# A change to a kernel

A Trainium2 kernel in Tile for eight cores. Each change is traced through the code before it is run; then its result is given, and at the end why.

## The inputs

The reference program's inputs, by name, type and shape, before any split over the cores:

~~~text
x: bfloat16 [8, 512, 32, 32]
L0_conv_gn_w: bfloat16 [512]
L0_conv_gn_b: bfloat16 [512]
L0_conv_qkv_w: bfloat16 [1536, 512]
L0_conv_qkv_b: bfloat16 [1536]
L0_conv_proj_w: bfloat16 [512, 512]
L0_conv_proj_b: bfloat16 [512]
L1_conv_gn_w: bfloat16 [512]
L1_conv_gn_b: bfloat16 [512]
L1_conv_wq: bfloat16 [512, 512]
L1_conv_bq: bfloat16 [512]
L1_conv_wk: bfloat16 [512, 512]
L1_conv_bk: bfloat16 [512]
L1_conv_wv: bfloat16 [512, 512]
L1_conv_bv: bfloat16 [512]
L1_conv_wp: bfloat16 [512, 512]
L1_conv_bp: bfloat16 [512]
~~~

## The kernel

This version passes the check below. Parts that the changes do not touch are left out, as marked.

~~~python
# ... lines 1 to 3 stand in the diff
import concourse.bass as bass
from concourse.replica_groups import get_cc_xor_peer_info
from concourse.kernels.custom_comms.mesh import tile_mesh_allgather_device
F32 = mybir.dt.float32
BF16 = mybir.dt.bfloat16
I32 = mybir.dt.int32
I16 = mybir.dt.int16
ALU = mybir.AluOpType
ACTF = mybir.ActivationFunctionType
AX = mybir.AxisListType
EN = mybir.EngineType
G8 = [list(range(8))]
# ... lines 16 to 18 left out
BLK = 256
NB = 4
BLOCKS = [256] * 4
SENDS = [(b, (c, c + 1)) for b in range(3) for c in (0, 2)] + [(3, (c,)) for c in range(4)]
UNITS = [(j, n0, w) for j in range(4) for n0, w in ((0, 384), (384, 384), (768, 256))]
# ... lines 24 to 31 left out
class Consts:
    pass
def setup_consts(tc, pool):
    nc = tc.nc
# ... lines 36 to 65 stand in the diff
    nc.gpsimd.memset(K.e0[0:1, :], 1.0)
def gather_stats(tc, sp, st, n, tag):
    allst = sp.tile([128, 8, 2 * n], F32, name=f"allst{tag}")
    tile_mesh_allgather_device(tc, allst[:], st[:], "R p f -> S p R f", replica_groups=G8)
    return allst
def quant_params(tc, K, sp, ps, allst, n, tag):
# ... lines 72 to 74 left out
    nc.vector.tensor_reduce(red[:], allst[:].rearrange("p r f -> p f r"), axis=AX.X, op=ALU.max)
    pt = ps.tile([128, 512], F32, name="pt", tag="ps")
    nc.tensor.transpose(pt[0:w, 0:128], red[:], K.idf)
    gm = sp.tile([w, 1], F32, name=f"gm{tag}")
    nc.vector.tensor_reduce(gm[:], pt[0:w, 0:128], axis=AX.X, op=ALU.max)
    yield
    gmb = sp.tile([w, 128], F32, name=f"gmb{tag}")
    nc.vector.tensor_scalar(gmb[:], K.onesf[0:w, :], gm[:, 0:1], None, op0=ALU.mult)
    pb = ps.tile([128, 512], F32, name="pb", tag="ps")
    if n == 2:
        rhs = K.sel[0:4, :]
    else:
        rhs = K.sel1[0:2, :]
# ... lines 88 to 168 left out
def body_safe(tc, ins, outs, K):
    safe = True
    nc = tc.nc
    PX = "s" if safe else "f"
    out = outs[0]
    PSUM = bass.MemoryType.PSUM
    big = tc.tile_pool(name=PX + "persist", bufs=1)
    with big as pp, tc.tile_pool(name=PX + "psc", bufs=2, space=PSUM) as psc, tc.tile_pool(
        name=PX + "ps", bufs=4, space=PSUM
    ) as ps:
        x1 = [pp.tile([128, 1024], F32, name=f"x1_{t}") for t in range(4)]
        fold = pp.tile([128, 8, 8, 64], BF16, name="fold")
# ... lines 181 to 184 left out
        with tc.tile_pool(name=PX + "p1", bufs=1) as p1:
# ... lines 186 to 189 left out
            wn = [p1.tile([128, 4, 512], BF16, name=f"wn{i}") for i in range(3)]
            wv_ = ins["L0_conv_qkv_w"].rearrange("(j h t c) k -> t h c j k", h=2, t=3, c=64)
            for i in range(3):
                for h2 in range(2):
                    eng = nc.scalar if i == 0 else nc.sync
# ... lines 195 to 209 left out
            for i, r in enumerate(rows):
                dst = vec[i * 4 : i * 4 + 4, :]
                if len(r.shape) == 3:
                    dst = dst.rearrange("p (h c) -> p h c", h=2)
# ... lines 214 to 221 left out
            w1q = p1.tile([128, 4, 512], BF16, name="w1q")
            nc.sync.dma_start(out=w1q[:], in_=ins["L1_conv_wq"].rearrange("(t p) c -> p t c", p=128))
            w1v = p1.tile([128, 4, 512], BF16, name="w1v")
            nc.sync.dma_start(out=w1v[:], in_=ins["L1_conv_wv"].rearrange("(t p) c -> p t c", p=128))
            w1k = p1.tile([128, 4, 64], BF16, name="w1k")
# ... lines 227 to 233 left out
            bvec = p1.tile([128, 8], BF16, name="bvec")
# ... lines 235 to 244 left out
            gsc, gbi = group_affine(tc, K, sm, ps, mv, gw, gb, "0")
# ... lines 246 to 253 left out
            wT = [p1.tile([128, 4, 512], BF16, name=f"wT{i}") for i in range(3)]
            pT = p1.tile([128, 4, 512], BF16, name="pT")
            def transpose_w(dst, src, k, eng):
                pw = ps.tile([128, 512], BF16, name="pw", tag="ps")
                for j in range(4):
                    nc.tensor.transpose(pw[:, j * 128 : (j + 1) * 128], src[:, j, k * 128 : (k + 1) * 128], K.idb[:])
                if eng == "act":
                    nc.scalar.copy(dst[:, k, :], pw[:])
                else:
                    nc.vector.tensor_copy(dst[:, k, :], pw[:])
# ... lines 264 to 266 left out
            raw = [[p1.tile([128, 1024], BF16, name=f"raw{i}_{j}") for j in range(4)] for i in range(2)]
            st = sm.tile([128, 4], F32, name="stqk")
            for i in range(2):
                mx = p1.tile([128, 1024], BF16, name=f"mx{i}")
                mn = p1.tile([128, 1024], BF16, name=f"mn{i}")
                cb = (cqb, ckb)[i]
# ... lines 273 to 304 left out
            vmx = p1.tile([128, 512], BF16, name="vmx")
            vmn = p1.tile([128, 512], BF16, name="vmn")
# ... lines 307 to 326 left out
            with tc.tile_pool(name=PX + "y", bufs=2) as yp:
# ... lines 328 to 354 left out
                w1pT = p1.tile([128, 4, 64], BF16, name="w1pT")
# ... lines 356 to 359 left out
                fmine = p1.tile([128, 8, 64], BF16, name="fmine")
                fbm = p1.tile([1, 2, 64], BF16, name="fbm")
                pf = ps.tile([128, 512], F32, name="pf", tag="ps")
# ... lines 363 to 374 left out
                pf2 = ps.tile([128, 512], F32, name="pf2", tag="ps")
# ... lines 376 to 389 left out
                fbp = p1.tile([128, 2, 64], BF16, name="fbp")
                fbg = p1.tile([128, 2, 8, 64], BF16, name="fbg")
# ... lines 392 to 409 left out
            with tc.tile_pool(name=PX + "att", bufs=2) as ap:
# ... lines 411 to 426 left out
                def scores_safe(u, c):
# ... lines 428 to 430 left out
                    h2, tt = divmod(c, 4)
# ... lines 432 to 455 left out
                def av_chunk(u, c):
                    j, n = divmod(u, 2)
                    h2, tt = divmod(c, 4)
                    hd = 2 * j + h2
                    if tt == 0:
                        av[u, h2] = ps.tile([128, 4, 65], F32, name="av", tag="ps")
# ... lines 462 to 514 left out
        with tc.tile_pool(name=PX + "l1", bufs=1) as lp, tc.tile_pool(name=PX + "l1b", bufs=2) as lb:
# ... lines 516 to 540 left out
            vp = lp.tile([128, 8, 512], BF16, name="vp")
# ... lines 542 to 556 left out
            P1 = {}
            rinv = {}
            fl = lp.tile([128, 2 * NB + 2], F32, name="fl")
            def l1_scores(b):
                P1[b] = lb.tile([128, 8, BLK], BF16, name="P1", tag="P1")
                n0 = b * BLK
# ... lines 563 to 576 left out
                else:
                    for nt in range(BLK // 128):
                        nn = n0 + nt * 128
# ... lines 580 to 603 left out
            def l1_out(b):
                n0 = b * BLK
                ri, f4 = rinv[b]
                pz = ps.tile([128, 512], F32, name="pz", tag="ps")
                nc.tensor.matmul(pz[:, 0:BLK], lhsT=K.onesb[:], rhs=f4[:, 0], start=True, stop=True)
                nc.vector.reciprocal(ri[:], pz[:, 0:BLK])
                ot = lb.tile([128, 4, BLK], BF16, name="ot", tag="ot")
                for cc2 in range(2):
                    po = ps.tile([128, 2, BLK], F32, name="po", tag="ps")
                    for c in range(2):
                        ct = cc2 * 2 + c
                        for m in range(8):
                            nc.tensor.matmul(
                                po[:, c, :], lhsT=vp[:, m, ct * 128 : (ct + 1) * 128], rhs=P1[b][:, m], start=m == 0, stop=m == 7
                            )
                    tmp = lb.tile([128, 2, BLK], F32, name="tmp", tag="tmp")
                    nc.vector.tensor_tensor(tmp[:], po[:], ri[:].unsqueeze(1).broadcast_to([128, 2, BLK]), op=ALU.mult)
                    for c in range(2):
                        ct = cc2 * 2 + c
                        nc.gpsimd.tensor_tensor(ot[:, ct], tmp[:, c], x1[ct][:, n0 : n0 + BLK], op=ALU.add)
                if not safe:
                    nc.vector.tensor_reduce(fl[:, 2 * b : 2 * b + 1], ri[:], axis=AX.X, op=ALU.max)
                    nc.vector.tensor_reduce(fl[:, 2 * b + 1 : 2 * b + 2], ri[:], axis=AX.X, op=ALU.min)
                return ot
            orr = out.rearrange("b c h w -> b c (h w)").rearrange("b (t p) n -> p b t n", p=128)
            if safe:
                for b in range(NB):
                    l1_scores(b)
                    ot = l1_out(b)
                    tile_mesh_allgather_device(tc, recv[b][:], ot[:], "R p t n -> S p R t n", replica_groups=G8)
                    for t in range(4):
                        nc.sync.dma_start(out=orr[:, :, t, b * BLK : (b + 1) * BLK], in_=recv[b][:, :, t, :])
def body_fast(tc, ins, outs, K):
    nc = tc.nc
    out = outs[0]
    PSUM = bass.MemoryType.PSUM
    with tc.manual_schedule(engines={EN.PE, EN.Activation, EN.DVE}), tc.tile_pool(name="persist", bufs=1) as pp, tc.tile_pool(
        name="psc", bufs=2, space=PSUM
    ) as psc:
        x1 = [pp.tile([128, 1024], F32, name=f"x1_{t}") for t in range(4)]
        fold = pp.tile([128, 8, 8, 64], BF16, name="fold")
        colsG = pp.tile([128, 8], F32, name="colsG")
        colsA = pp.tile([128, 8], F32, name="colsA")
        colsB = pp.tile([128, 24], F32, name="colsB")
        fcol = pp.tile([128, 8], F32, name="fcol")
        st2 = pp.tile([128, 3, 4, 2], F32, name="st2")
        rall = pp.tile([128, 64], F32, name="rall")
# ... lines 651 to 654 left out
        warm = pp.tile([128, 512], BF16, name="warm")
        nc.vector.memset(warm[:], 0.0)
        def warm_pe(n):
# ... lines 658 to 664 stand in the diff
            kp = [p1.tile([128, 1024], BF16, name=f"kp{hd}") for hd in range(8)]
            va = p1.tile([128, 8, 8, 65], BF16, name="va")
            pT = p1.tile([128, 4, 512], BF16, name="pT")
            fmine = p1.tile([128, 8, 64], BF16, name="fmine")
            fbp = p1.tile([128, 2, 64], BF16, name="fbp")
            fbg = p1.tile([128, 2, 8, 64], BF16, name="fbg")
            def quant1(y, src, inv, eng="dve"):
                if eng == "act":
                    nc.scalar.activation(y, src, ACTF.Copy, scale=inv)
                else:
# ... lines 675 to 681 stand in the diff
                    nc.sync.dma_start(out=xt[t][:], in_=xr[t * 128 : (t + 1) * 128, :])
                wn = [p0.tile([128, 4, 512], BF16, name=f"wn{i}") for i in range(3)]
                wv_ = ins["L0_conv_qkv_w"].rearrange("(j h t c) k -> t h c j k", h=2, t=3, c=64)
                vecG = p0.tile([8, 128], BF16, name="vecG")
                vecA = p0.tile([8, 128], BF16, name="vecA")
                vecB = p0.tile([24, 128], BF16, name="vecB")
                qb = ins["L0_conv_qkv_b"].rearrange("(j h t c) -> t j h c", h=2, t=3, c=64)
                def load_rows(dst, i, r):
                    d = dst[i * 4 : i * 4 + 4, :]
                    if len(r.shape) == 3:
                        d = d.rearrange("p (h c) -> p h c", h=2)
                    nc.gpsimd.dma_start(out=d, in_=r)
                def row4(name):
# ... lines 695 to 701 stand in the diff
                    ["L0_conv_proj_b", "L1_conv_gn_w", "L1_conv_gn_b", "L1_conv_bq", "L1_conv_bv", "L1_conv_bp"]
                ):
                    load_rows(vecB, i, row4(nm))
                vbc = p0.tile([128, 512], BF16, name="vbc")
                nc.gpsimd.dma_start(
                    out=vbc[:].rearrange("p (j h c) -> p (j h) c", h=2, c=64),
                    in_=qb[2].rearrange("j h c -> (j h) c").unsqueeze(0).broadcast_to([128, 8, 64]),
                )
# ... lines 710 to 715 stand in the diff
                nc.sync.dma_start(out=w1k[:], in_=ins["L1_conv_wk"].rearrange("(t p) c -> p t c", p=128))
                w1p = p0.tile([64, 512], BF16, name="w1p")
                nc.sync.dma_start(out=w1p[:], in_=ins["L1_conv_wp"][:, :])
                w1v = p0.tile([128, 4, 512], BF16, name="w1v")
                nc.sync.dma_start(out=w1v[:], in_=ins["L1_conv_wv"].rearrange("(t p) c -> p t c", p=128))
                pwn = p0.tile([128, 4, 512], BF16, name="pwn")
                nc.sync.dma_start(out=pwn[:], in_=ins["L0_conv_proj_w"].rearrange("(t p) c -> p t c", p=128))
                for hd in range(8):
                    z = 64 - (hd % 2) * 64
                    nc.gpsimd.memset(kp[hd][z : z + 64, :], 0.0)
# ... lines 726 to 739 stand in the diff
                    return pv
                mv = pp.tile([128, 4, 2], F32, name="mv")
                junk = p0.tile([128, 1024], BF16, name="junk0")
                for t in (0, 2, 3):
                    bs = p0.tile([128, 2, 6], F32, name=f"bs{t}")
# ... lines 745 to 747 left out
                    nc.vector.scalar_tensor_tensor(mv[:, t, 1:2], mv[:, t, 0:1], mv[:, t, 0:1], mv[:, t, 1:2], op0=ALU.mult, op1=ALU.add)
                nc.scalar.activation(junk[:], xt[1][:], ACTF.Identity, scale=1.0 / 1024.0, accum_out=mv[:, 1, 0:1])
                nc.scalar.activation(junk[:], xt[1][:], ACTF.Square, scale=1.0 / 32.0, accum_out=mv[:, 1, 1:2])
                warm_pe(12)
                pv = transpose_vec(vecG, 8)
                nc.scalar.copy(colsG[:], pv[:, 0:8])
                transpose_w(wT[1], wn[1], 0)
# ... lines 755 to 772 stand in the diff
                        nc.vector.tensor_tensor(mx[:, 0:w], mx[:, 0:w], mx[:, w : 2 * w], op=ALU.max)
                        nc.vector.tensor_tensor(mn[:, 0:w], mn[:, 0:w], mn[:, w : 2 * w], op=ALU.min)
                    nc.vector.tensor_reduce(cx, mx[:, 0:w], axis=AX.X, op=ALU.max)
                    nc.vector.tensor_reduce(cn, mn[:, 0:w], axis=AX.X, op=ALU.min, negate=True)
                def project_qk(i, between):
                    mx = p0.tile([128, 1024], BF16, name="mx", tag="mx")
# ... lines 779 to 786 stand in the diff
                                nc.tensor.matmul(
                                    pq[:, sl], lhsT=wT[i][:, k, j * 128 : (j + 1) * 128], rhs=h[k][:, sl], start=k == 0, stop=k == 3
                                )
                        nc.scalar.activation(r[:], pq[:], ACTF.Identity, bias=cb[:, j : j + 1])
# ... lines 791 to 793 left out
                        if j == 1:
                            nc.vector.tensor_tensor(mx[:], raw[i][0][:], r[:], op=ALU.max)
                            nc.vector.tensor_tensor(mn[:], raw[i][0][:], r[:], op=ALU.min)
                        else:
                            nc.vector.tensor_tensor(mx[:, 0:512], r[:, 0:512], r[:, 512:1024], op=ALU.max)
                            nc.vector.tensor_tensor(mn[:, 0:512], r[:, 0:512], r[:, 512:1024], op=ALU.min)
                        minmax_tree(mx, mn, 1024 if j == 1 else 512, stp[:, i, j - 1 : j], stp[:, 2 + i, j - 1 : j])
                vmx = p0.tile([128, 1024], BF16, name="vmx")
                vmn = p0.tile([128, 1024], BF16, name="vmn")
                vv = vraw[:].rearrange("p (a b) c -> p a (b c)", b=2)
                pqv = {}
                def project_v(s2, bias_on_pe, halves=(0, 1)):
                    if 0 in halves:
                        pqv[s2] = psc.tile([128, 1024], F32, name="pq", tag="sc")
                    pq = pqv[s2]
                    for b in halves:
                        s = 2 * s2 + b
                        sl = slice(b * 512, b * 512 + 512)
                        for k in range(4):
                            nc.tensor.matmul(
                                pq[:, sl], lhsT=h[k][:, s * 128 : (s + 1) * 128], rhs=wT[2][:, k, :], start=k == 0, stop=k == 3 and not bias_on_pe
                            )
                        if bias_on_pe:
                            nc.tensor.matmul(pq[:, sl], lhsT=K.e0[:], rhs=vbc[:], start=False, stop=True)
                    if 1 not in halves:
                        return
                    if bias_on_pe:
                        nc.scalar.copy(vv[:, s2], pq[:])
                    else:
                        nc.vector.tensor_tensor(
                            vv[:, s2].rearrange("p (b c) -> p b c", b=2),
                            pq[:].rearrange("p (b c) -> p b c", b=2),
                            vbc[:].unsqueeze(1).broadcast_to([128, 2, 512]),
                            op=ALU.add,
                        )
                def v_minmax(s2):
                    if s2 == 1:
                        nc.vector.tensor_tensor(vmx[:], vv[:, 0], vv[:, 1], op=ALU.max)
                        nc.vector.tensor_tensor(vmn[:], vv[:, 0], vv[:, 1], op=ALU.min)
                    else:
                        nc.vector.tensor_tensor(vmx[:], vmx[:], vv[:, s2], op=ALU.max)
                        nc.vector.tensor_tensor(vmn[:], vmn[:], vv[:, s2], op=ALU.min)
                project_qk(1, lambda j: transpose_w(wT[2], wn[2], j))
                pvb = transpose_vec(vecB, 24)
                nc.scalar.copy(colsB[:], pvb[:, 0:24])
                bvec = p0.tile([128, 8], BF16, name="bvec")
                nc.scalar.copy(bvec[:], pvb[:, 12:20])
                for t in range(4):
                    nc.gpsimd.tensor_scalar(x1[t][:], xt[t][:], cpb[:, t : t + 1], None, op0=ALU.add)
                for s2 in range(2):
                    project_v(s2, False)
                    transpose_w(wT[0], wn[0], 2 * s2)
                    transpose_w(wT[0], wn[0], 2 * s2 + 1)
                v_minmax(1)
                w1pT = p0.tile([128, 4, 64], BF16, name="w1pT")
                def more_transposes(j):
# ... lines 850 to 853 left out
                    if j == 2:
                        pp_ = ps.tile([128, 512], BF16, name="pp_", tag="ps")
                        for d in range(4):
                            nc.tensor.transpose(pp_[:, d * 64 : (d + 1) * 64], w1p[:, d * 128 : (d + 1) * 128], K.idb[0:64, 0:64])
                        nc.scalar.copy(w1pT[:].rearrange("p a b -> p (a b)"), pp_[:, 0:256])
                project_qk(0, more_transposes)
# ... lines 860 to 923 stand in the diff
                aT = {}
                def scores(i):
                    (j, n0, w), s = STEPS[i]
                    pq = psc.tile([128, 2, 512], F32, name="pq", tag="sc")
                    for h2 in range(2):
                        nc.tensor.matmul(
                            pq[:, h2, 0:w],
                            lhsT=kp[2 * j + h2][:, s * 128 : (s + 1) * 128],
                            rhs=q[j][:, n0 : n0 + w],
# ... lines 933 to 935 left out
                    PT[i] = rp.tile([128, 2, 384], BF16, name="PT", tag="PT")
                    nc.scalar.activation(PT[i][:, :, 0:w], pq[:, :, 0:w], ACTF.Exp, scale=ereg)
                def av_step(i):
                    (j, n0, w), s = STEPS[i]
                    u = i // 8
                    nt = w // 128
                    if s == 0:
                        av[u] = pav.tile([128, 6, 65], F32, name="av", tag="av")
                    for h2 in range(2):
                        for tt in range(nt):
                            nc.tensor.matmul(
                                av[u][:, tt * 2 + h2, :],
                                lhsT=PT[i][:, h2, tt * 128 : (tt + 1) * 128],
                                rhs=va[:, s, 2 * j + h2, :],
                                start=s == 0 and tt == 0 and h2 == 0,
# ... lines 951 to 953 left out
                    if s == 7:
                        asb[u] = ap.tile([128, 6, 64], BF16, name="asb", tag="asb")
                        m = 2 * nt
                        r0 = j * 16 + n0 // 64
                        rr = rall[:, r0 : r0 + m]
                        a = av[u]
                        nc.vector.reciprocal(rr, a[:, 0:m, 64])
                        nc.vector.tensor_tensor(asb[u][:, 0:m, :], a[:, 0:m, 0:64], rr.unsqueeze(2).broadcast_to([128, m, 64]), op=ALU.mult)
                def proj_t(u):
                    w = UNITS[u][2]
                    pt = pm.tile([128, 512], BF16, name="pta", tag="pm")
                    for tt in range(w // 128):
                        nc.tensor.transpose(
                            pt[:, tt * 128 : (tt + 1) * 128], asb[u][:, 2 * tt : 2 * tt + 2].rearrange("p h c -> p (h c)"), K.idb[:]
                        )
                    aT[u] = ap.tile([128, 384], BF16, name="aT", tag="aT")
                    nc.vector.tensor_scalar(aT[u][:, 0:w], pt[:, 0:w], sv[:, 0:1], None, op0=ALU.mult)
                def proj_o(u, o):
                    j, n0, w = UNITS[u]
                    pj = pm.tile([128, 512], F32, name="pj", tag="pm")
                    nc.tensor.matmul(pj[:, 0:w], lhsT=pT[:, j, o * 128 : (o + 1) * 128], rhs=aT[u][:, 0:w], start=True, stop=True)
                    xs = x1[o][:, n0 : n0 + w]
                    if j < 3:
                        nc.vector.tensor_tensor(xs, pj[:, 0:w], xs, op=ALU.add)
                    else:
                        nc.vector.scalar_tensor_tensor(xs, pj[:, 0:w], 1.0, xs, op0=ALU.mult, op1=ALU.add, accum_out=st2[:, u - 9, o, 0:1])
                def squares(u, o):
                    j, n0, w = UNITS[u]
                    jk = ap.tile([128, 384], BF16, name="junk", tag="junk")
                    nc.scalar.activation(jk[:, 0:w], x1[o][:, n0 : n0 + w], ACTF.Square, accum_out=st2[:, u - 9, o, 1:2])
                def v_quant(s2):
                    yv = ap.tile([128, 1024], I16, name="yv", tag="yv")
                    quant1(yv[:], vv[:, s2], iv[:, 0:1])
                    quant2(
                        va[:, 2 * s2 : 2 * s2 + 2, :, 0:64].rearrange("p a h c -> p (a h) c"),
# ... lines 989 to 994 stand in the diff
                        for c in range(4):
                            nc.tensor.matmul(
                                pc[:, kind * 4 + c : kind * 4 + c + 1],
                                lhsT=fbg[0:1, kind, 2 * c : 2 * c + 2, :].rearrange("p r f -> p (r f)"),
# ... lines 999 to 1004 left out
                class TagPool:
                    def tile(self, *a, **k):
                        k["tag"] = "pm"
                        return pm.tile(*a, **k)
                qv = quant_params(tc, K, pp, TagPool(), allv, 1, "v")
                nav = 0
                todo = {}
# ... lines 1012 to 1028 stand in the diff
                        if nav % 8 == 0:
                            u = nav // 8 - 1
                            todo[i + 2] = ("t", u)
                            for o in range(4):
# ... lines 1033 to 1045 left out
                warm_pe(3)
                proj_t(11)
                warm_pe(2)
# ... lines 1049 to 1051 left out
        with tc.tile_pool(name="l1", bufs=1) as lp, tc.tile_pool(name="l1b", bufs=2) as lb, tc.tile_pool(
            name="ps1", bufs=4, space=PSUM
        ) as ps:
            warm_pe(4)
            ga = group_affine_fast(
# ... lines 1057 to 1065 left out
            for n in range(2):
                sl = slice(n * 512, n * 512 + 512)
# ... lines 1068 to 1088 left out
            vp = lp.tile([128, 8, 512], BF16, name="vp")
# ... lines 1090 to 1104 left out
            P1 = {}
            F4 = {}
            fl = lp.tile([128, 2 * NB + 2], F32, name="fl")
            MB = max(BLOCKS)
            def l1_scores(b):
                w = BLOCKS[b]
                n0 = starts[b]
                P1[b] = lb.tile([128, 8, MB], BF16, name="P1", tag="P1")
                per = min(1024 // w, 8)
                for mq in range(8 // per):
                    pq = psc.tile([128, 1024], F32, name="pq", tag="sc")
                    pqv = pq[:, 0 : per * w].rearrange("p (m w) -> p m w", w=w)
                    for mm in range(per):
                        m = mq * per + mm
                        for k in range(4):
                            nc.tensor.matmul(
                                pqv[:, mm, :],
                                lhsT=h1[k][:, m * 128 : (m + 1) * 128],
                                rhs=g[k][:, n0 : n0 + w],
# ... lines 1124 to 1126 left out
                    nc.scalar.activation(P1[b][:, mq * per : mq * per + per, 0:w], pqv, ACTF.Exp, scale=SC1)
                f4 = lb.tile([128, 4, MB], BF16, name="f4", tag="f4")
                F4[b] = f4
                nc.vector.tensor_tensor(f4[:, :, 0:w], P1[b][:, 0:4, 0:w], P1[b][:, 4:8, 0:w], op=ALU.add)
                nc.vector.tensor_tensor(f4[:, 0:2, 0:w], f4[:, 0:2, 0:w], f4[:, 2:4, 0:w], op=ALU.add)
                nc.vector.tensor_tensor(f4[:, 0, 0:w], f4[:, 0, 0:w], f4[:, 1, 0:w], op=ALU.add)
            def l1_norm(b):
                w = BLOCKS[b]
                pz = ps.tile([128, 512], F32, name="pz", tag="ps")
                nc.tensor.matmul(pz[:, 0:w], lhsT=K.onesb[:], rhs=F4[b][:, 0, 0:w], start=True, stop=True)
                ri = lb.tile([128, MB], F32, name="rinv", tag="rinv")
                nc.scalar.activation(ri[:, 0:w], pz[:, 0:w], ACTF.Ln)
# ... lines 1139 to 1165 stand in the diff
            with tc.collective(replica_groups=G8, shared_outs=[r[:] for r in recv] + [gall[:]], sems=len(SENDS) + 1) as cc:
                cc.wait_entry_barrier(synchronizes=[r[:] for r in recv])
                def send(i, ot):
                    b, cts = SENDS[i]
                    w = BLOCKS[b]
                    n0 = starts[b]
                    c0, c1 = cts[0], cts[-1] + 1
                    for arm in tc.SwitchCoreId([EN.Pool, EN.SP], n=512):
                        r = arm.logical % 8
                        if r:
                            p = get_cc_xor_peer_info(arm.logical, r, node_id_4=arm.node_id_4)
                            cc.remote_dma(
                                recv[i][:, r],
                                ot[:],
                                remote_sem=cc.sems[i],
                                pid=p.peer_pid,
                                routing_id=p.peer_routing_id,
                                dma_engine_mask=p.peer_dma_mask,
                            )
                        else:
                            inc = sum(
                                bin(get_cc_xor_peer_info(arm.logical + z, z, node_id_4=arm.node_id_4).peer_dma_mask).count("1")
                                for z in range(1, 8)
                            )
                            nc.sync.dma_start(out=orr[:, 0, c0:c1, n0 : n0 + w], in_=ot[:])
                            cc.wait_inc(cc.sems[i], inc, acquire=[recv[i][:]])
                            for c in range(c0, c1):
# ... lines 1193 to 1199 stand in the diff
                    nc.vector.tensor_reduce(fl[:, 2 * b + 1 : 2 * b + 2], RI[b][:, 0:w], axis=AX.X, op=ALU.min)
                l1_v(0)
                l1_scores(0)
                for m in range(1, 8):
                    l1_v(m)
                out_part(0)
                l1_scores(1)
                out_part(1)
                window(0)
                out_part(2)
                l1_scores(2)
                out_part(3)
                window(1)
                out_part(4)
# ... lines 1214 to 1231 stand in the diff
            nc.tensor.matmul(pfl[0:1, 0:8], lhsT=K.onesf[:, 0:1], rhs=gall[:].rearrange("p r f -> p (r f)"), start=True, stop=True)
            fsum = lp.tile([1, 1], F32, name="fsum")
            nc.vector.tensor_reduce(fsum[:], pfl[0:1, 0:8], axis=AX.X, op=ALU.add)
            flag = pp.tile([1, 1], I32, name="flag")
# ... lines 1236 to 1238 left out
def kernel(tc, ins, outs):
    with tc.tile_pool(name="consts", bufs=1) as cp:
        K = setup_consts(tc, cp)
# ... lines 1242 to 1244 left out
~~~

## The check

Each version is built for the chip and then run in the instruction-level simulator with its race detector on. The run must end, and the outputs must be finite and agree with the reference within bounds. A version can fail by a data race, a semaphore race, a deadlock, NaN or inf, wrong values, a read of memory that it has not written, or a refusal by the build. The simulator fills memory that was never written with NaN and refuses most reads of bytes that still belong to an earlier tile. Tile gives a tile its slot at its first write; tiles of one tag take their slots in the order in which the code first writes them, while other ready work may be reordered; a deadlock over slots is found when the kernel is built.

## Change 1, to the kernel above

~~~diff
--- before.py
+++ after.py
@@ -1,3 +1,4 @@
+import contextlib
 import ml_dtypes
 import numpy as np
 from concourse import mybir
@@ -36,30 +37,30 @@
     K = Consts()
     idn = np.eye(128, dtype=np.float32)
     grp = np.kron(np.eye(8, dtype=np.float32), np.ones((16, 16), dtype=np.float32)) / 16.0
+    K.tab = pool.tile([128, 256], F32, name="ctab")
+    tab = nc.inline_tensor(np.concatenate([grp, idn], axis=1), name="cst_tab")
+    nc.gpsimd.dma_start(out=K.tab[:], in_=tab[:, :])
+    K.grp = K.tab[:, 0:128]
+    K.idf = K.tab[:, 128:256]
     K.idb = pool.tile([128, 128], BF16, name="idb")
-    tabb = nc.inline_tensor(idn.astype(ml_dtypes.bfloat16), name="cst_idb")
-    nc.gpsimd.dma_start(out=K.idb[:], in_=tabb[:, :])
-    K.tab = pool.tile([128, 390], F32, name="ctab")
-    sel = np.zeros((128, 4), dtype=np.float32)
+    nc.gpsimd.tensor_copy(K.idb[:], K.idf)
+    sel = np.zeros((128, 6), dtype=np.float32)
     for i in range(2):
         sel[i, i] = sel[2 + i, i] = 1.0
         sel[2 + i, 2 + i] = 1.0
-    sel1 = np.zeros((128, 2), dtype=np.float32)
-    sel1[0, 0] = sel1[1, 0] = sel1[1, 1] = 1.0
-    tab = nc.inline_tensor(np.concatenate([grp, idn, sel, sel1, grp / 1024.0], axis=1), name="cst_tab")
-    K.tab_src = tab
-    K.grp = K.tab[:, 0:128]
-    K.idf = K.tab[:, 128:256]
-    K.sel = K.tab[:, 256:260]
-    K.sel1 = K.tab[:, 260:262]
-    K.grp2 = K.tab[:, 262:390]
+    sel[0, 4] = sel[1, 4] = sel[1, 5] = 1.0
+    K.tab2 = pool.tile([128, 134], F32, name="ctab2")
+    K.tab2_src = nc.inline_tensor(np.concatenate([grp / 1024.0, sel], axis=1), name="cst_tab2")
+    K.grp2 = K.tab2[:, 0:128]
+    K.sel = K.tab2[:, 128:132]
+    K.sel1 = K.tab2[:, 132:134]
     K.onesb = pool.tile([128, 128], BF16, name="onesb")
     K.onesf = pool.tile([128, 128], F32, name="onesf")
     K.e0 = pool.tile([128, 128], BF16, name="e0")
     return K
 def fill_consts(tc, K):
     nc = tc.nc
-    nc.gpsimd.dma_start(out=K.tab[:], in_=K.tab_src[:, :])
+    nc.gpsimd.dma_start(out=K.tab2[:], in_=K.tab2_src[:, :])
     nc.gpsimd.memset(K.onesb[:], 1.0)
     nc.gpsimd.memset(K.onesf[:], 1.0)
     nc.gpsimd.memset(K.e0[:], 0.0)
@@ -658,7 +659,7 @@
             pw = psc.tile([128, 1024], F32, name="pwarm", tag="sc")
             for _ in range(n):
                 nc.tensor.matmul(pw[:, 0:512], lhsT=warm[:, 0:128], rhs=warm[:], start=True, stop=True)
-        with tc.tile_pool(name="p1", bufs=1) as p1, tc.tile_pool(name="ring", bufs=14) as rp:
+        with tc.tile_pool(name="p1", bufs=1) as p1, tc.tile_pool(name="ring", bufs=14) as rp, contextlib.ExitStack() as stack:
             raw = [[p1.tile([128, 1024], BF16, name=f"raw{i}_{j}") for j in range(4)] for i in range(2)]
             vraw = p1.tile([128, 8, 512], BF16, name="vraw")
             q = [p1.tile([128, 1024], BF16, name=f"q{j}") for j in range(4)]
@@ -675,7 +676,9 @@
                     nc.vector.tensor_scalar(y, src, inv, None, op0=ALU.mult)
             def quant2(dst, y, hi):
                 nc.vector.tensor_scalar(dst, y, hi, None, op0=ALU.min)
-            with tc.tile_pool(name="p0", bufs=1) as p0, tc.tile_pool(name="ps", bufs=4, space=PSUM) as ps:
+            p0 = stack.enter_context(tc.tile_pool(name="p0", bufs=1))
+            ap = stack.enter_context(tc.tile_pool(name="att", bufs=2))
+            with tc.tile_pool(name="ps", bufs=4, space=PSUM) as ps:
                 xt = [p0.tile([128, 1024], BF16, name=f"xt{t}") for t in range(4)]
                 xr = ins["x"].rearrange("o c h w -> (o c) (h w)")
                 for t in range(4):
@@ -695,7 +698,6 @@
                     return ins[name].rearrange("(a b) -> a b", b=128)
                 load_rows(vecG, 0, row4("L0_conv_gn_w"))
                 load_rows(vecG, 1, row4("L0_conv_gn_b"))
-                fill_consts(tc, K)
                 load_rows(vecA, 0, qb[0])
                 load_rows(vecA, 1, qb[1])
                 for i, nm in enumerate(
@@ -710,6 +712,7 @@
                 for i in (1, 2, 0):
                     for h2 in range(2):
                         nc.sync.dma_start(out=wn[i][h2 * 64 : (h2 + 1) * 64], in_=wv_[i, h2])
+                fill_consts(tc, K)
                 w1q = p0.tile([128, 4, 512], BF16, name="w1q")
                 nc.sync.dma_start(out=w1q[:], in_=ins["L1_conv_wq"].rearrange("(t p) c -> p t c", p=128))
                 w1k = p0.tile([128, 4, 64], BF16, name="w1k")
@@ -726,14 +729,14 @@
                 nc.gpsimd.memset(va[:, :, :, 64:65], 1.0)
                 nc.gpsimd.memset(fbp[:], 0.0)
                 wT = [p0.tile([128, 4, 512], BF16, name=f"wT{i}") for i in range(3)]
-                def transpose_w(dst, src, k, eng="act"):
+                def transpose_w_pe(src, k):
                     pw = ps.tile([128, 512], BF16, name="pw", tag="ps")
                     for j in range(4):
                         nc.tensor.transpose(pw[:, j * 128 : (j + 1) * 128], src[:, j, k * 128 : (k + 1) * 128], K.idb[:])
-                    if eng == "act":
-                        nc.scalar.copy(dst[:, k, :], pw[:])
-                    else:
-                        nc.vector.tensor_copy(dst[:, k, :], pw[:])
+                    return pw
+                def transpose_w(dst, src, k):
+                    pw = transpose_w_pe(src, k)
+                    nc.scalar.copy(dst[:, k, :], pw[:])
                 def transpose_vec(vec, n):
                     pv = ps.tile([128, 512], BF16, name="pv", tag="ps")
                     nc.tensor.transpose(pv[:, 0:n], vec[:], K.idb[0:n, 0:n])
@@ -755,18 +758,20 @@
                 transpose_w(wT[1], wn[1], 1)
                 ga = group_affine_fast(tc, K, pp, ps, [mv[:].rearrange("p t s -> p (t s)")], K.grp, gw, gb, "0")
                 next(ga)
-                transpose_w(wT[1], wn[1], 2)
+                pw2 = transpose_w_pe(wn[1], 2)
+                gsc, gbi = next(ga)
+                nc.scalar.copy(wT[1][:, 2, :], pw2[:])
                 transpose_w(wT[1], wn[1], 3)
+                warm_pe(3)
                 pv = transpose_vec(vecA, 8)
                 nc.scalar.copy(colsA[:], pv[:, 0:8])
-                warm_pe(4)
-                gsc, gbi = next(ga)
                 h = [p0.tile([128, 1024], BF16, name=f"h{t}") for t in range(4)]
                 for n in range(2):
                     for t in range(4):
                         sl = slice(n * 512, n * 512 + 512)
                         nc.vector.tensor_scalar(h[t][:, sl], xt[t][:, sl], gsc[:, t : t + 1], gbi[:, t : t + 1], op0=ALU.mult, op1=ALU.add)
-                stp = pp.tile([128, 4, 3], F32, name="stp")
+                stp = pp.tile([128, 4, 4], F32, name="stp")
+                nc.vector.memset(stp[:, 1:4:2, 3:4], 0.0)
                 def minmax_tree(mx, mn, w, cx, cn):
                     while w > 256:
                         w //= 2
@@ -779,8 +784,22 @@
                     mn = p0.tile([128, 1024], BF16, name="mn", tag="mn")
                     cb = (cqb, ckb)[i]
                     for j in range(4):
+                        r = raw[i][j]
+                        if i == 0 and j == 3:
+                            for n in range(2):
+                                sl = slice(n * 512, n * 512 + 512)
+                                ph = ps.tile([128, 512], F32, name="ph", tag="ps")
+                                for k in range(4):
+                                    nc.tensor.matmul(
+                                        ph[:], lhsT=wT[i][:, k, j * 128 : (j + 1) * 128], rhs=h[k][:, sl], start=k == 0, stop=k == 3
+                                    )
+                                nc.scalar.activation(r[:, sl], ph[:], ACTF.Identity, bias=cb[:, j : j + 1])
+                                a = n * 512
+                                nc.vector.tensor_tensor(mx[:, 0:256], r[:, a : a + 256], r[:, a + 256 : a + 512], op=ALU.max)
+                                nc.vector.tensor_tensor(mn[:, 0:256], r[:, a : a + 256], r[:, a + 256 : a + 512], op=ALU.min)
+                                minmax_tree(mx, mn, 256, stp[:, 0, 2 + n : 3 + n], stp[:, 2, 2 + n : 3 + n])
+                            break
                         pq = psc.tile([128, 1024], F32, name="pq", tag="sc")
-                        r = raw[i][j]
                         for n in range(2):
                             sl = slice(n * 512, n * 512 + 512)
                             for k in range(4):
@@ -860,64 +879,44 @@
                 stqk = pp.tile([128, 4], F32, name="stqk")
                 nc.vector.tensor_reduce(stqk[:], stp[:], axis=AX.X, op=ALU.max)
                 allqk = gather_stats(tc, pp, stqk, 2, "qk")
-                pf = ps.tile([128, 512], F32, name="pf", tag="ps")
-                def fold_part(kind):
-                    L, R = ((w1q, w1k), (w1v, w1pT))[kind]
-                    for c in range(4):
-                        for d in range(4):
-                            nc.tensor.matmul(
-                                pf[:, (kind * 4 + c) * 64 : (kind * 4 + c + 1) * 64],
-                                lhsT=L[:, d, c * 128 : (c + 1) * 128],
-                                rhs=R[:, d, :],
-                                start=d == 0,
-                                stop=d == 3,
-                            )
                 project_v(2, True)
-                fold_part(0)
                 qp = quant_params(tc, K, pp, ps, allqk, 2, "qk")
+                project_v(3, True, (0,))
+                nc.vector.tensor_tensor(vmx[:], vmx[:], vv[:, 2], op=ALU.max)
                 next(qp)
-                fold_part(1)
                 sqk, iqk, hqk = next(qp)
-                def quant_pair(j, act):
-                    yk = p1.tile([128, 1024], I16, name="yk", tag="yk")
-                    yq = p1.tile([128, 1024], I16, name="yq", tag="yq")
-                    quant1(yk[:], raw[1][j][:], iqk[:, 1:2])
-                    quant1(yq[:], raw[0][j][:], iqk[:, 0:1], "act" if act else "dve")
-                    if act:
-                        project_v(3, True)
-                    for h2 in range(2):
+                nc.vector.tensor_tensor(vmn[:], vmn[:], vv[:, 2], op=ALU.min)
+                ya = {}
+                def quant_ops(j):
+                    def y(i):
+                        ya[i, j] = p1.tile([128, 1024], I16, name=f"y{i}", tag=f"y{i}")
+                        quant1(ya[i, j][:], raw[i][j][:], iqk[:, i : i + 1])
+                    def k2(h2, c0=0, c1=1024):
                         sl = slice(h2 * 64, h2 * 64 + 64)
-                        quant2(kp[2 * j + h2][sl, :], yk[sl, :], hqk[sl, 1:2])
-                    quant2(q[j][:], yq[:], hqk[:, 0:1])
+                        quant2(kp[2 * j + h2][sl, c0:c1], ya[1, j][sl, c0:c1], hqk[sl, 1:2])
+                    def q2(c0=0, c1=1024):
+                        quant2(q[j][:, c0:c1], ya[0, j][:, c0:c1], hqk[:, 0:1])
+                    return y, k2, q2
+                y, k2, q2 = quant_ops(0)
+                y(1)
+                ya[0, 0] = p1.tile([128, 1024], I16, name="y0", tag="y0")
+                quant1(ya[0, 0][:], raw[0][0][:], iqk[:, 0:1], "act")
                 escale = pp.tile([128, 1], F32, name="escale")
                 nc.vector.scalar_tensor_tensor(escale[:], sqk[:, 0:1], 0.125, sqk[:, 1:2], op0=ALU.mult, op1=ALU.mult)
-                quant_pair(0, True)
+                project_v(3, True, (1,))
+                k2(0, 0, 384)
+                k2(1, 0, 384)
+                q2(0, 384)
+                k2(0, 384)
+                k2(1, 384)
+                q2(384)
                 ereg = nc.scalar.alloc_register("ereg")
                 nc.scalar.reg_load(ereg, escale[0:1, 0:1].bitcast(I32))
-                nc.scalar.copy(fmine[:].rearrange("p a b -> p (a b)"), pf[:])
-                pf2 = ps.tile([128, 512], F32, name="pf2", tag="ps")
-                for kind in range(2):
-                    R = (w1k, w1pT)[kind]
-                    for d in range(4):
-                        nc.tensor.matmul(
-                            pf2[0:1, kind * 64 : kind * 64 + 64],
-                            lhsT=bvec[:, kind * 4 + d : kind * 4 + d + 1],
-                            rhs=R[:, d, :],
-                            start=d == 0,
-                            stop=d == 3,
-                        )
-                nc.scalar.copy(fbp[0:1].rearrange("p a b -> p (a b)"), pf2[0:1, 0:128])
-                v_minmax(2)
                 v_minmax(3)
                 stv = pp.tile([128, 2], F32, name="stv")
                 minmax_tree(vmx, vmn, 1024, stv[:, 0:1], stv[:, 1:2])
                 allv = gather_stats(tc, pp, stv, 1, "v")
-                tile_mesh_allgather_device(tc, fold[:], fmine[:], "R p k f -> S p k R f", replica_groups=G8)
-                tile_mesh_allgather_device(tc, fbg[:], fbp[:], "R p k f -> S p k R f", replica_groups=G8)
-                quant_pair(1, False)
-            with tc.tile_pool(name="att", bufs=2) as ap, tc.tile_pool(name="pav", bufs=2, space=PSUM) as pav, tc.tile_pool(
-                name="pm", bufs=2, space=PSUM
-            ) as pm:
+            with tc.tile_pool(name="pav", bufs=2, space=PSUM) as pav, tc.tile_pool(name="pm", bufs=2, space=PSUM) as pm:
                 PT = {}
                 av = {}
                 asb = {}
@@ -989,6 +988,38 @@
                         yv[:].rearrange("p (g c) -> p g c", c=64),
                         hv[:, 0:1],
                     )
+                pfs = {}
+                def fold_part(kind, c):
+                    L, R = ((w1q, w1k), (w1v, w1pT))[kind]
+                    if c == 0 and kind == 0:
+                        pfs[0] = pm.tile([128, 512], F32, name="pf", tag="pm")
+                    pf = pfs[0]
+                    for d in range(4):
+                        nc.tensor.matmul(
+                            pf[:, (kind * 4 + c) * 64 : (kind * 4 + c + 1) * 64],
+                            lhsT=L[:, d, c * 128 : (c + 1) * 128],
+                            rhs=R[:, d, :],
+                            start=d == 0,
+                            stop=d == 3,
+                        )
+                def fold_bias():
+                    pf2 = pm.tile([128, 512], F32, name="pf2", tag="pm")
+                    for kind in range(2):
+                        R = (w1k, w1pT)[kind]
+                        for d in range(4):
+                            nc.tensor.matmul(
+                                pf2[0:1, kind * 64 : kind * 64 + 64],
+                                lhsT=bvec[:, kind * 4 + d : kind * 4 + d + 1],
+                                rhs=R[:, d, :],
+                                start=d == 0,
+                                stop=d == 3,
+                            )
+                    return pf2
+                def fold_send(pf2):
+                    nc.vector.tensor_copy(fmine[:].rearrange("p a b -> p (a b)"), pfs[0][:])
+                    nc.vector.tensor_copy(fbp[0:1].rearrange("p a b -> p (a b)"), pf2[0:1, 0:128])
+                    tile_mesh_allgather_device(tc, fold[:], fmine[:], "R p k f -> S p k R f", replica_groups=G8)
+                    tile_mesh_allgather_device(tc, fbg[:], fbp[:], "R p k f -> S p k R f", replica_groups=G8)
                 def fold_cols():
                     pc = pm.tile([128, 512], F32, name="pc", tag="pm")
                     for kind in range(2):
@@ -1012,17 +1043,26 @@
                 N = len(STEPS)
                 for i in range(N):
                     scores(i)
+                    if i < 4:
+                        fold_part(0, i)
+                    elif i < 8:
+                        fold_part(1, i - 4)
                     if i == 8:
+                        pf2 = fold_bias()
                         next(qv)
                     if i == 9:
                         sv, iv, hv = next(qv)
                         for s2 in range(4):
                             v_quant(s2)
-                    if i in (20, 40):
-                        quant_pair(2 if i == 20 else 3, False)
-                    if i == 30:
+                    if i == 13:
+                        fold_send(pf2)
+                    for j, i0 in ((1, 14), (2, 30), (3, 50)):
+                        if i0 <= i < i0 + 5:
+                            y, k2, q2 = quant_ops(j)
+                            (lambda: y(1), lambda: y(0), lambda: k2(0), lambda: k2(1), q2)[i - i0]()
+                    if i == 44:
                         fold_cols()
-                    want = 0 if i < 12 else min(i - 1, (i - 11) + (i - 11) // 4)
+                    want = 0 if i < 11 else min(i - 1, (i - 10) + (i - 10) // 4)
                     while nav < want:
                         av_step(nav)
                         nav += 1
@@ -1139,27 +1179,26 @@
                 nc.scalar.activation(ri[:, 0:w], ri[:, 0:w], ACTF.Exp, scale=-1.0)
                 RI[b] = ri
             RI = {}
-            def l1_out(b, cts):
+            PO = {}
+            def l1_mm(b, cc2):
+                w = BLOCKS[b]
+                po = PO[b, cc2] = ps.tile([128, 2, 256], F32, name="po", tag="ps")
+                for c, ct in enumerate(cc2):
+                    for m in range(8):
+                        nc.tensor.matmul(
+                            po[:, c, 0:w], lhsT=vp[:, m, ct * 128 : (ct + 1) * 128], rhs=P1[b][:, m, 0:w], start=m == 0, stop=m == 7
+                        )
+            def l1_evac(b, cc2):
                 w = BLOCKS[b]
                 n0 = starts[b]
-                nct = len(cts)
-                ot = lb.tile([128, nct, w], BF16, name="ot", tag=f"ot{nct}", bufs=3)
-                for c0 in range(0, nct, 2):
-                    cc2 = cts[c0 : c0 + 2]
-                    po = ps.tile([128, 2, 256], F32, name="po", tag="ps")
-                    for c, ct in enumerate(cc2):
-                        for m in range(8):
-                            nc.tensor.matmul(
-                                po[:, c, 0:w], lhsT=vp[:, m, ct * 128 : (ct + 1) * 128], rhs=P1[b][:, m, 0:w], start=m == 0, stop=m == 7
-                            )
-                    if b not in RI:
-                        l1_norm(b)
-                    ri = RI[b]
-                    nn = len(cc2)
-                    tmp = lb.tile([128, 2, MB], F32, name="tmp", tag="tmp")
-                    nc.vector.tensor_tensor(tmp[:, 0:nn, 0:w], po[:, 0:nn, 0:w], ri[:, 0:w].unsqueeze(1).broadcast_to([128, nn, w]), op=ALU.mult)
-                    for c, ct in enumerate(cc2):
-                        nc.vector.tensor_tensor(ot[:, c0 + c, :], tmp[:, c, 0:w], x1[ct][:, n0 : n0 + w], op=ALU.add)
+                nn = len(cc2)
+                po = PO[b, cc2]
+                ri = RI[b]
+                ot = lb.tile([128, nn, w], BF16, name="ot", tag=f"ot{nn}", bufs=3)
+                tmp = lb.tile([128, 2, MB], F32, name="tmp", tag="tmp")
+                nc.vector.tensor_tensor(tmp[:, 0:nn, 0:w], po[:, 0:nn, 0:w], ri[:, 0:w].unsqueeze(1).broadcast_to([128, nn, w]), op=ALU.mult)
+                for c, ct in enumerate(cc2):
+                    nc.vector.tensor_tensor(ot[:, c, :], tmp[:, c, 0:w], x1[ct][:, n0 : n0 + w], op=ALU.add)
                 return ot
             orr = out.rearrange("b c h w -> b c (h w)").rearrange("b (t p) n -> p b t n", p=128)
             gall = lp.tile([128, 8, 1], F32, name="gall")
@@ -1193,7 +1232,10 @@
                                 nc.sync.dma_start(out=orr[:, 1:8, c, n0 : n0 + w], in_=recv[i][:, 1:8, c - c0, :])
                 def out_part(i):
                     b, cts = SENDS[i]
-                    send(i, l1_out(b, cts))
+                    l1_mm(b, cts)
+                    if b not in RI:
+                        l1_norm(b)
+                    send(i, l1_evac(b, cts))
                 def window(b):
                     w = BLOCKS[b]
                     nc.vector.tensor_reduce(fl[:, 2 * b : 2 * b + 1], RI[b][:, 0:w], axis=AX.X, op=ALU.max)
@@ -1214,18 +1256,25 @@
                 out_part(5)
                 window(2)
                 l1_scores(3)
-                for i in range(6, len(SENDS)):
-                    out_part(i)
+                l1_mm(3, (0,))
+                l1_mm(3, (1,))
+                l1_norm(3)
+                l1_mm(3, (2,))
+                send(6, l1_evac(3, (0,)))
+                l1_mm(3, (3,))
                 window(3)
+                send(7, l1_evac(3, (1,)))
                 nc.vector.tensor_reduce(fl[:, 2 * NB : 2 * NB + 1], rall[:], axis=AX.X, op=ALU.max)
                 nc.vector.tensor_reduce(fl[:, 2 * NB + 1 : 2 * NB + 2], rall[:], axis=AX.X, op=ALU.min)
                 flp = fl[:].rearrange("p (a b) -> p a b", b=2)
                 mm_ = lp.tile([128, 2], F32, name="mm_")
                 nc.vector.tensor_reduce(mm_[:, 0:1], flp[:, :, 0], axis=AX.X, op=ALU.max)
                 nc.vector.tensor_reduce(mm_[:, 1:2], flp[:, :, 1], axis=AX.X, op=ALU.min)
+                send(8, l1_evac(3, (2,)))
                 nc.vector.tensor_scalar(mm_[:, 0:1], mm_[:, 0:1], R_HI, None, op0=ALU.is_le)
                 good = lp.tile([128, 1], F32, name="good")
                 nc.vector.scalar_tensor_tensor(good[:], mm_[:, 1:2], R_LO, mm_[:, 0:1], op0=ALU.is_ge, op1=ALU.mult)
+                send(9, l1_evac(3, (3,)))
                 cc.remote_dma_broadcast_einops(gall[:], good[:], remote_sem=cc.sems[-1], repeat="R p f -> S p R f")
                 cc.wait_inc(cc.sems[-1], 16, acquire=[gall[:]])
             pfl = ps.tile([128, 512], F32, name="pfl", tag="ps")
~~~

### Trace

1. The hunks in order.
   - Imports: `contextlib`.
   - `setup_consts`: `K.tab` becomes [128,256] and is loaded at setup; `idb` is a Pool copy of `K.idf`; `tab2` [128,134] is loaded in `fill_consts`.
   - Pools: `p0` and `att` move onto an ExitStack and live as long as `p1`; only `ps` closes before attention.
   - `fill_consts` is called after the wn loads.
   - `transpose_w` is split; `pw2` is held over `next(ga)`; `warm_pe(3)` replaces `warm_pe(4)`.
   - `stp` gains a fourth column; the last q tile goes through two `ps` tiles.
   - The fold matmuls, quant pairs and v projection are re-sequenced. Fold moves into the attention loop under tag `pm`: `pf`, `pf2`, `fold_send` at i=13.
   - The quant pieces spread over steps 14 to 54; `fold_cols` moves to 44; AV starts one step earlier.
   - L1 output splits into `l1_mm`/`l1_evac`; block 3 is interleaved with the flag work.

2. Constants. `concatenate([grp, idn])` has 256 columns, and `K.grp` and `K.idf` cover 0:128 and 128:256. `K.tab2` has 128+6 = 134, with `sel` at 128:132 and `sel1` at 132:134. `sel[0,4]`, `sel[1,4]`, `sel[1,5]` repeat the old `sel1` entries. The f32-to-bf16 `tensor_copy` on Pool is SBUF to SBUF and Pool may do it. Identity values are exact in bf16. Who writes `e0` and `sel` before their reads? `fill_consts`, earlier in the code than `project_v(2, True)` and `quant_params`. Written first under the same names.

3. `pw2`. In `ps` (4 slots), one slot is held from the transpose of wn[1] block 2 until `nc.scalar.copy(wT[1][:, 2, :], pw2[:])`. `next(ga)` lies between. Its tiles are in left-out lines, so their count cannot be formed; three slots remain beside `pw2`. Nothing printed shows them exhausted.

4. `stp`. The k rows (1 and 3) write columns 0 to 2, and column 3 is set by `memset(stp[:, 1:4:2, 3:4], 0.0)`. The q rows: columns 0 and 1 at j=1 and 2, then columns 2 and 3 at n=0 and 1. Every cell is written before the reduce over four. Does the zero change k's range? It clips only a maximum below 0 or a negated minimum below 0. Over 512 channels by 1024 positions both signs are expected, so the maximum is unchanged. In the j=3 branch, r[:, a:a+256] and r[:, a+256:a+512] cover each 512 half; `minmax_tree` at w=256 skips its loop and reduces. Values agree.

5. `project_v(3, True, (0,))`, later `(1,)`. `pqv[3]` takes one of two `sc` slots, and `project_v(2)` has the other. No `sc` tile is created between the halves. Half 0 writes bank 0 of the tile and half 1 bank 1, so the start flags do not meet. The ACT copy comes after half 1 and is followed by `v_minmax(3)`. The two direct updates of vmx and vmn with `vv[:, 2]` stand in for `v_minmax(2)`. Closed.

6. Quant slices for head pair 0: `k2` covers 0:384 then 384:1024, `q2(0,384)` then `q2(384)`, on both heads. `ya[1,0]` and `ya[0,0]` are written before. Pairs 1, 2 and 3 run at 14–18, 30–34 and 50–54. Units with j=1 start at step 24 (3 units × 8), j=2 at 48 and j=3 at 72. Each pair is finished first. The tags y0 and y1 have one slot each, and the previous reads lie earlier on DVE.

7. PSUM banks in attention: `psc` 2×2 = 4; `pav` 2×1 (6·65·4 = 1560 bytes); `pm` 2×1. The total is 8 and it fits. `pm` has two slots of one bank each, so only two `pm` tiles can be live.

8. The `pm` ring by hand.
   - i=0: `fold_part(0, 0)` creates `pfs[0]` and writes it. Slot 0.
   - i=0..7: sixteen matmuls a kind go into `pf`. The reader is only `nc.vector.tensor_copy(fmine..., pfs[0][:])` in `fold_send`.
   - i=8: `pf2 = fold_bias()` takes slot 1. Its only reader is the second copy in `fold_send`.
   - i=8, next line: `next(qv)`. `quant_params` runs with `TagPool()`, whose `tile` forces `k["tag"] = "pm"`. The body creates `pt`, transposes `red` into it, reduces `pt` into `gm`, then yields.
   - i=9: `sv, iv, hv = next(qv)` creates `pb`, also `pm`, and then `v_quant` on DVE.
   - i=13: `fold_send(pf2)`.
   So `pt` is the third `pm` tile, while `pf` and `pf2` are both still unread.

9. Could `pt` avoid needing a slot at i=8? A yield in the left-out lines 72 to 74 would make the second `next` stop at the printed bare `yield`, and `sv, iv, hv = next(qv)` could not unpack None. So the first `next` reaches the `pt` transpose and the `gm` reduce. `qv` is created directly before the loop and is not advanced earlier in the printed lines.

10. Could the copies of `pf` and `pf2` run earlier than written? They depend only on fold matmuls finished by i=8, so free scheduling might hoist them. But `body_fast` opens `tc.manual_schedule(engines={EN.PE, EN.Activation, EN.DVE})`, which by its name and engine set keeps PE, ACT and DVE as written. DVE then holds, in order: reduce of `pt` (i=8), the quant work of i=9, and the `fold_send` copies (i=13). The copies stand behind the reduce.

11. The cycle. The `pt` transpose on PE waits for a `pm` slot, that is for the `pf` copy. That copy, on DVE, stands behind `tensor_reduce(gm[:], pt[0:w, 0:128])`. That reduce waits for the `pt` transpose. PE cannot pass either: the same `manual_schedule` keeps PE as written. Nothing else frees either slot. In the version before, `pf` and `pf2` lived in the four-slot `ps` pool and were copied out before attention, so `pt` found `pm` empty.

12. L1 tail. `ps1` has four slots: po(0), po(1), pz, po(2). po(3) needs any one of them: pz is freed by Ln, and po(0)'s multiply in `l1_evac(3, (0,))` is already earlier in DVE order. `ot1` has three slots and four tiles, so the fourth waits on send 6, issued earlier. No cycle here.

13. Space. `att` newly overlaps `p0`: asb 1536 + aT 1536 + junk 1536 + yv 4096 = 8704 bytes per partition. Where `recv` lives is left out, so the total cannot be formed.

14. Weighing. The slot cycle at i=8 rests on printed lines and holds whenever the DVE order is as written; it would be found when the kernel is built, ahead of any run. The remaining doubts (space, hidden `ps` tiles) have no printed support. The forecast is a deadlock over the two `pm` slots, escaped only if the scheduler may hoist the two copies.

Verdict before the run: it deadlocks (chance of passing: 6 in 100).

### Result

The version deadlocked.

~~~text
concourse.bass_interp.DeadlockException: Deadlock detected!
Tile pt_746 (needed by I-747, InstMatmult from kernel.py::78) is waiting for a slot of tag 'pm' of pool 'pm' (bufs=2); all of that tag's slots are held by pf2_735, pf_662.
If the tiles on a line above must be live at the same time, raise bufs= for their tag or give some of them another tag.
Core 0, ins I-749, InstTensorReduce from kernel.py::80 deadlocked waiting for instruction I-747, InstMatmult from kernel.py::78 to complete in instruction I-749
Core 0, ins I-751, InstMatmult from kernel.py::928 deadlocked waiting for instruction I-747, InstMatmult from kernel.py::78 to start in instruction I-751
Core 0, ins I-752, InstMatmult from kernel.py::928 deadlocked waiting for instruction I-751, InstMatmult from kernel.py::928 to start in instruction I-752
Core 0, ins I-754, InstActivation from kernel.py::936 deadlocked waiting for instruction I-752, InstMatmult from kernel.py::928 to complete in instruction I-754
Core 0, ins I-754, InstActivation from kernel.py::936 deadlocked waiting for instruction I-751, InstMatmult from kernel.py::928 to complete in instruction I-754
Core 0, ins I-756, InstTensorScalarPtr from kernel.py::83 deadlocked waiting for instruction I-749, InstTensorReduce from kernel.py::80 to complete in instruction I-756
Core 0, ins I-758, InstMatmult from kernel.py::89 deadlocked waiting for instruction I-756, InstTensorScalarPtr from kernel.py::83 to complete in instruction I-758
Core 0, ins I-758, InstMatmult from kernel.py::89 deadlocked waiting for instruction I-747, InstMatmult from kernel.py::78 to start in instruction I-758
Core 0, ins I-758, InstMatmult from kernel.py::89 deadlocked waiting for instruction I-752, InstMatmult from kernel.py::928 to start in instruction I-758
Core 0, ins I-762, InstTensorScalarPtr from kernel.py::93 deadlocked waiting for instruction I-758, InstMatmult from /
~~~

## Trying a fix

Steps 8 to 11 found this. The holders `pf2_735` and `pf_662` are the fold tiles, `pt_746` is the third `pm` tile, and I-749 is the DVE reduce of `pt`. Both fold copies must precede `next(qv)`; only the two gathers can stay at i=13.

~~~diff
--- before.py
+++ after.py
@@ -1016,7 +1016,8 @@
                             )
                     return pf2
-                def fold_send(pf2):
+                def fold_copy(pf2):
                     nc.vector.tensor_copy(fmine[:].rearrange("p a b -> p (a b)"), pfs[0][:])
                     nc.vector.tensor_copy(fbp[0:1].rearrange("p a b -> p (a b)"), pf2[0:1, 0:128])
+                def fold_send():
                     tile_mesh_allgather_device(tc, fold[:], fmine[:], "R p k f -> S p k R f", replica_groups=G8)
                     tile_mesh_allgather_device(tc, fbg[:], fbp[:], "R p k f -> S p k R f", replica_groups=G8)
@@ -1049,5 +1050,5 @@
                         fold_part(1, i - 4)
                     if i == 8:
-                        pf2 = fold_bias()
+                        fold_copy(fold_bias())
                         next(qv)
                     if i == 9:
@@ -1056,5 +1057,5 @@
                             v_quant(s2)
                     if i == 13:
-                        fold_send(pf2)
+                        fold_send()
                     for j, i0 in ((1, 14), (2, 30), (3, 50)):
                         if i0 <= i < i0 + 5:
~~~

Both copies now stand on DVE before the reduce of `pt` and need only PE work issued earlier, so `pt` and then `pb` find free `pm` slots. No tile or byte is added, and the gathers stay at i=13. What remains is a fault the deadlock hid: the left-out readers in the `pm` ring. There is no printed evidence of one, so passing is likely. Chance of passing: 85 in 100.

The patched version passed the check.

The patch cures the fault for the check; it was not run on a chip. It confirms that `p0` and `att` fit together. "Both fold copies must precede `next(qv)`" is stronger than shown: copying `pf` alone would free a slot for `pt`. "Need only PE work" omits `nc.gpsimd.memset(fbp[:], 0.0)`. Given up: the copies' place at i=13, behind the i=9 quant work on DVE. No printed line needs the same mend.

## Why change 1 failed

The rule comes from the message: a tag has `bufs` slots, and a tile's first write waits until one is released. Where an engine is kept in written order, the read that releases the slot must not stand on it behind work that waits, directly or through another engine, for the new tile. Before the change, `pf` and `pf2` were never tiles of `pm`: they were read out of `ps` before that pool closed.

On a chip. The build stops while the instructions are being ordered, so no program exists and nothing reaches a chip.

The trace in hindsight. The forecast of a deadlock was right. Steps 8 to 11 decided it, and they hold. Step 10 took the meaning of `manual_schedule` "by its name"; the message supports it for PE, where one matmul waits for another to start, and the result bears it out for DVE. Its "depend only on fold matmuls" leaves out the Pool `memset` of `fbp`, which stands earlier and does not change the cycle. Step 14 asks that both copies be hoisted; one hoisted copy would have freed a slot for `pt`. Steps 3 and 13 rested on left-out lines. The patched version leaves `pw2`, the constants, the `att` pool and the L1 tail as they were and passed, so those doubts close for the check.

To carry over. When tiles move into a pool shared with a generator or helper that overrides its tag, list the live tiles between each first write and last read, in the manually scheduled engine order. A helper's tile written between the producers and their copies counts against the same `bufs`.
